# Final-tile pipelining, PE warm-up, early bias seeding of the accumulators, and the binary-input check moved from VectorE to TensorE

A Trainium2 kernel in raw Bass, reviewed for correctness before it was run.

## The reference

~~~python
import numpy as np
import jax
import jax.numpy as jnp
def _softmax(x, axis=-1):
    return jax.nn.softmax(x, axis=axis)
def _gelu(x):
    return jax.nn.gelu(x, approximate=True)
def _silu(x):
    return jax.nn.silu(x)
def _sigmoid(x):
    return jax.nn.sigmoid(x)
def _layernorm(x, axis=-1, eps=1e-05):
    m = jnp.mean(x, axis=axis, keepdims=True)
    v = jnp.var(x, axis=axis, keepdims=True)
    return (x - m) / jnp.sqrt(v + eps)
def _scatter_add(tgt, idx, src, axis=0):
    return tgt.at[idx].add(src)
def _segment_sum(src, seg, n):
    return jax.ops.segment_sum(src, seg, n)
kernel_name = 'mk_rec_standalone_d1_rec_r8_546657'
def setup_inputs(seed: int=0):
    np.random.seed(seed)
    _w = jnp.asarray
    def _rec_inputs():
        import jax
        import jax.numpy as jnp
        _rk = jax.random.key(seed)
        r_x = jax.random.randint(jax.random.fold_in(_rk, 1), (512, 6250), 0, 2, jnp.int32)
        return r_x
    r_x = _rec_inputs()
    def _L0_rec_setup():
        import jax, jax.numpy as jnp
        import numpy as np
        B, VOCAB, F = (512, 6250, 64)
        key = jax.random.key(seed)
        k1, k2 = jax.random.split(key, 2)
        x = jax.random.randint(k1, (B, VOCAB), 0, 2, dtype=jnp.int32)
        V = jax.random.normal(k2, (VOCAB, F), dtype=jnp.float32) * 0.05
        bias = jnp.zeros((VOCAB, 1), dtype=jnp.float32)
        g_bias = jnp.zeros((), dtype=jnp.float32)
        return {'x': x, 'V': V, 'bias': bias, 'g_bias': g_bias}
    _L0_rec_all = _L0_rec_setup()
    _L0_rec_in = {k: v for k, v in _L0_rec_all.items() if k in ('V', 'bias', 'g_bias')}
    del _L0_rec_all
    return {'r_x': r_x, 'L0_rec_V': _L0_rec_in['V'], 'L0_rec_bias': _L0_rec_in['bias'], 'L0_rec_g_bias': _L0_rec_in['g_bias']}
def reference(r_x, L0_rec_V, L0_rec_bias, L0_rec_g_bias):
    import jax
    import jax.numpy as jnp
    def _L0_rec_ref(x, V, bias, g_bias):
        import jax, jax.numpy as jnp
        import numpy as np
        B, VOCAB, F = (512, 6250, 64)
        xf = x.astype(V.dtype)
        xv = xf @ V
        sum_sq = jnp.sum(xv * xv, axis=-1)
        sq_sum = xf @ jnp.sum(V * V, axis=-1)
        second_order = 0.5 * (sum_sq - sq_sum)
        linear = g_bias + xf @ bias
        return linear + second_order[:, None]
    y = _L0_rec_ref(r_x, L0_rec_V, L0_rec_bias, L0_rec_g_bias)
    return y
_drawn_inputs = setup_inputs
def setup_inputs(seed=0):
    import zlib
    import numpy as np
    out = dict(_drawn_inputs(seed))
    spreads = {'L0_rec_bias': (0.0, 0.1)}
    factors = {}
    for name, (base, spread) in spreads.items():
        noise = np.random.default_rng([zlib.crc32(name.encode()), seed]).standard_normal(out[name].shape)
        drawn = base * np.exp(spread * noise) if base else spread * noise
        out[name] = jnp.asarray(drawn.astype(out[name].dtype))
    for name, factor in factors.items():
        out[name] = (out[name] * factor).astype(out[name].dtype)
    return out
~~~

## The kernel before

This version passed the check below.

~~~python
import concourse.bass as bass
from concourse import mybir
from contextlib import ExitStack
def factorization_machine(nc, x, V, bias, g_bias, out):
    fp32 = mybir.dt.float32
    bf16 = mybir.dt.bfloat16
    fp8 = mybir.dt.float8e4
    i32 = mybir.dt.int32
    u32 = mybir.dt.uint32
    ALU = mybir.AluOpType
    ACT = mybir.ActivationFunctionType
    AX = mybir.AxisListType
    B, K = x.shape
    F = V.shape[1]
    P = 128
    S = 32
    QUAD = 4
    W = QUAD * S
    NQ = P // S
    T = B // P
    GT = P // S
    G = B // S
    NC = -(-K // P)
    ND = NC // QUAD
    Q = NC * S
    QW = Q // QUAD
    OVER = NQ * Q - K
    START = [i * Q for i in range(NQ - 1)] + [K - Q]
    assert NC == QUAD * ND + 1 and OVER < S and T == QUAD
    E = F + 1
    PARTS = 3
    STRIDE = F + 2
    TOP_BITS = 0xC0C0C0C0
    PAIR = 2
    J = PAIR * QUAD
    W2 = PAIR * W
    NS = ND // PAIR
    PIECES = [(t, d, d + 6) for t in range(T - 1) for d in (0, 6)] + [(T - 1, 0, 6), (T - 1, 6, 10), (T - 1, 10, ND)]
    FIRST_PIECE = [2 * t for t in range(T)]
    TURNS = []
    for k, (t, d0, d1) in enumerate(PIECES):
        for s in range(d0 // PAIR, d1 // PAIR, 3):
            end = min(s + 3, d1 // PAIR)
            TURNS += [(k, t, s, end, [h]) for h in range(PAIR)]
    LAST_TURN = [max(u for u, turn in enumerate(TURNS) if turn[1] == t) for t in range(T)]
    ODD_BEHIND = LAST_TURN[:T - 1] + [LAST_TURN[T - 2] + 2]
    V_LOADS = [(0, 4), (4, 8), (8, 12)]
    HALVES = [(t, ND) for t in range(T - 1)] + [(T - 1, 6)]
    NP = ND // 2
    NL = len(V_LOADS)
    def chunks(d0, d1):
        return QUAD * d0, QUAD * d1 + (d1 == ND)
    ctx = ExitStack()
    with ctx:
        def sb(name, shape, dt):
            return ctx.enter_context(nc.sbuf_tensor(name, shape, dt))
        def ps(name, shape):
            return ctx.enter_context(nc.psum_tensor(name, shape, fp32))
        def sem(name):
            return ctx.enter_context(nc.semaphore(name))
        x_all = sb("x_all", [P, G * Q], i32)
        x_words = x_all[:, 0:G * QW].bitcast(u32).rearrange("p (t g w) -> p t g w", t=T, g=GT)
        x_turned = x_all[:, G * QW:G * QW + T * ND * P].bitcast(u32).rearrange("p (t d b) -> p t d b", t=T, d=ND)
        x_in = x_all[:, :].rearrange("p (g l) -> p g l", g=G)
        odd_cast = sb("odd_cast", [P, T, GT, S], bf16)
        odd_turned = sb("odd_turned", [P, T, GT, S], bf16)
        v_in = sb("v_in", [P, NC, F], fp32)
        v_rest = sb("v_rest", [P, NC, F], fp32)
        v_sq = sb("v_sq", [P, NC, F], fp32)
        wall = sb("wall", [P, NC, PARTS, STRIDE], bf16)
        bias_in = sb("bias_in", [P, W2], fp32)
        bias_turned = sb("bias_turned", [P, J, S], fp32)
        bias_odd = sb("bias_odd", [P, S], fp32)
        w_sum = sb("w_sum", [P, NC], fp32)
        w_all = sb("w_all", [P, NC], fp32)
        w_rest = sb("w_rest", [P, NC], fp32)
        ones = sb("ones", [P, P], fp32)
        g_in = sb("g_in", [1, 1], fp32)
        table_in = sb("table_in", [P, 1], fp32)
        xv = sb("xv", [P, T, E], fp32)
        xv_sq = sb("xv_sq", [P, F], fp32)
        y_sb = sb("y_sb", [P, T], fp32)
        seen = sb("seen", [P, GT * S * PAIR], u32)
        foreign = sb("foreign", [P, 5], fp32)
        foreign_any = sb("foreign_any", [P, 1], fp32)
        quarters = sb("quarters", [P, 4], fp32)
        minus_half = sb("minus_half", [P, 1], fp32)
        from_half = sb("from_half", [P, 4], fp32)
        general = sb("general", [1, 1], i32)
        scratch = v_sq[:, :, :].rearrange("p n f -> p (n f)")
        gen_float = scratch[:, 0:B].rearrange("p (g c) -> p g c", g=G)
        gen_turned = scratch[:, B:2 * B]
        gen_weights = scratch[:, 2 * B:2 * B + E]
        gen_sum = scratch[:, 3 * B:3 * B + T * E]
        squares = scratch.bitcast(bf16).rearrange("p (g l) -> p g l", g=GT)
        xv_ps = [ps(f"xv_ps{t}", [P, PARTS, E]) for t in range(T)]
        foreign_ps = ps("foreign_ps", [1, 1])
        gen_ps = ps("gen_ps", [P, T * E])
        g_ps = ps("g_ps", [P, 1])
        x_landed = [sem(f"x_landed{k}") for k in range(len(PIECES))]
        v_landed = [sem(f"v_landed{n}") for n in range(NL)]
        bias_landed = sem("bias_landed")
        g_landed = sem("g_landed")
        bias_cleared = sem("bias_cleared")
        overlap_cleared = sem("overlap_cleared")
        bias_cut = sem("bias_cut")
        quarters_set = sem("quarters_set")
        foreign_found = sem("foreign_found")
        consts_set = sem("consts_set")
        table_loaded = sem("table_loaded")
        bias_turned_ready = sem("bias_turned_ready")
        high_placed = sem("high_placed")
        rest_ready = sem("rest_ready")
        mid_placed = sem("mid_placed")
        low_placed = sem("low_placed")
        v_squared = sem("v_squared")
        v_summed = sem("v_summed")
        w_ready = sem("w_ready")
        w_rest_ready = sem("w_rest_ready")
        w_placed = sem("w_placed")
        odd_cast_ready = sem("odd_cast_ready")
        odd_turned_ready = sem("odd_turned_ready")
        x_turned_ready = sem("x_turned_ready")
        x_seen = sem("x_seen")
        masked = sem("masked")
        multiplied = sem("multiplied")
        xv_ready = sem("xv_ready")
        y_ready = sem("y_ready")
        foreign_ready = sem("foreign_ready")
        half_squared = sem("half_squared")
        foreign_summed = sem("foreign_summed")
        general_ready = sem("general_ready")
        out_done = sem("out_done")
        gen_x_landed = sem("gen_x_landed")
        gen_float_ready = sem("gen_float_ready")
        gen_turned_ready = sem("gen_turned_ready")
        gen_weights_ready = sem("gen_weights_ready")
        gen_multiplied = sem("gen_multiplied")
        gen_added = sem("gen_added")
        g_spread = sem("g_spread")
        g_added = sem("g_added")
        V_COUNT = [16 * (NQ + (NQ if n == NL - 1 else 0)) for n in range(NL)]
        def load_v(queue, n, quarters):
            d0, d1 = V_LOADS[n]
            for i in quarters:
                queue.dma_start(
                    v_in[S * i:S * i + S, QUAD * d0:QUAD * d1, :].rearrange("c (s j) f -> c s (j f)", j=J),
                    V[START[i] + S + d0 * W:START[i] + S + d1 * W, :].rearrange("(s c j) f -> c s (j f)", c=S, j=J)
                ).then_inc(v_landed[n], 16)
        def load_x(queue, k):
            t, d0, d1 = PIECES[k]
            lo, hi = (S + d0 * W if d0 else 0), S + d1 * W
            rows = x.rearrange("(g r m) l -> m r g l", r=S, m=T)[t]
            for i in range(NQ):
                queue.dma_start(x_words[S * i:S * i + S, t, :, lo // QUAD:hi // QUAD].bitcast(fp8),
                                rows[:, :, START[i] + lo:START[i] + hi]).then_inc(x_landed[k], 16)
        def gen_steps(loop, step):
            with loop(0, NS) as s:
                for j in range(J):
                    step(s * J + j, x_in[:, :, bass.ds(s * W2 + S, W2)].rearrange("p g (c j) -> p j g c", j=J)[:, j],
                         s * J + j)
            step(NC - 1, x_in[:, :, 0:S], NC - 1)
        def halves(words):
            return words.bitcast(bf16).rearrange("p (e h) -> p h e", h=2)[:, 1]
        def v_part(tile, n):
            a, b = chunks(2 * n, 2 * n + 2)
            return tile[:, a:b, :]
        def upper(tile, n):
            a, b = chunks(2 * n, 2 * n + 2)
            return tile[:, a:b, :].bitcast(bf16).rearrange("p n (f h) -> p h n f", h=2)[:, 1]
        def placed(n, part):
            a, b = chunks(2 * n, 2 * n + 2)
            return wall[:, a:b, part, 0:F]
        block = ctx.enter_context(nc.Block())
        @block.sync
        def _(sp):
            for n in range(NL):
                load_v(sp, n, (0, 1))
            sp.wait_ge(bias_cleared, 1)
            sp.dma_start(bias_in[0:1, W2 - S:W2], bias[0:S, :].rearrange("l o -> o l")).then_inc(bias_landed, 16)
            sp.dma_start(bias_in[1:1 + NS, :], bias[S:Q, :].rearrange("(s l) o -> s (l o)", l=W2)
                         ).then_inc(bias_landed, 16)
            for i in range(1, NQ):
                sp.dma_start(bias_in[S * i:S * i + 1 + NS, :],
                             bias[START[i] + S - W2:START[i] + Q, :].rearrange("(s l) o -> s (l o)", l=W2)
                             ).then_inc(bias_landed, 16)
            sp.dma_start(g_in[:, :], g_bias.rearrange("(a b) -> a b", b=1)).then_inc(g_landed, 16)
            for i in range(NQ):
                sp.dma_start(v_in[S * i:S * i + S, NC - 1, :], V[START[i]:START[i] + S, :]).then_inc(v_landed[NL - 1], 16)
            y_out = out.rearrange("(p m) o -> p (m o)", m=T)
            sp.wait_ge(y_ready, T)
            sp.dma_start(y_out, y_sb[:, :]).then_inc(out_done, 16)
            sp.wait_ge(general_ready, 1)
            with sp.If(sp.value_load(general[0:1, 0:1], min_val=0, max_val=1) > 0):
                for m in range(T):
                    rows = x.rearrange("(g r m) l -> m r g l", r=S, m=T)[m]
                    for i in range(NQ):
                        sp.dma_start(x_in[S * i:S * i + S, GT * m:GT * m + GT, :],
                                     rows[:, :, START[i]:START[i] + Q]).then_inc(gen_x_landed, 16)
                sp.wait_ge(y_ready, 2 * T)
                sp.dma_start(y_out, y_sb[:, :]).then_inc(out_done, 16)
                sp.wait_ge(out_done, 32)
            sp.wait_ge(out_done, 16)
        @block.gpsimd
        def _(pool):
            def place_low(n):
                pool.wait_ge(rest_ready, n + 1)
                nc.gpsimd.tensor_tensor(placed(n, 2), v_part(v_rest, n), upper(v_rest, n), ALU.subtract
                                        ).then_inc(low_placed, 1)
            def cast_odd(t):
                pool.wait_ge(x_landed[FIRST_PIECE[t]], 16 * NQ)
                nc.gpsimd.tensor_copy(odd_cast[:, t, :, :], x_words[:, t, :, 0:S // QUAD].bitcast(fp8)).then_inc(odd_cast_ready, 1)
            load_x(pool, 0)
            load_x(pool, 1)
            load_x(pool, 2)
            place_low(0)
            place_low(1)
            load_x(pool, 3)
            place_low(2)
            place_low(3)
            load_x(pool, 4)
            place_low(4)
            place_low(5)
            cast_odd(0)
            load_x(pool, 5)
            cast_odd(1)
            load_x(pool, 6)
            load_x(pool, 7)
            load_x(pool, 8)
            cast_odd(2)
            cast_odd(3)
        @block.scalar
        def _(act):
            for n in range(NL):
                load_v(act, n, (2, 3))
            act.wait_ge(consts_set, 2)
            nc.scalar.activation(table_in[:, :], ones[:, 0:1], ACT.Square).then_inc(table_loaded, 1)
            def square_and_place_high(n):
                act.wait_ge(v_landed[n // 2], V_COUNT[n // 2])
                if n == NP - 1:
                    act.wait_ge(overlap_cleared, 1)
                nc.scalar.activation(v_part(v_sq, n), v_part(v_in, n), ACT.Square).then_inc(v_squared, 1)
                nc.scalar.copy(placed(n, 0), upper(v_in, n)).then_inc(high_placed, 1)
            def place_mid(n):
                act.wait_ge(rest_ready, n + 1)
                nc.scalar.copy(placed(n, 1), upper(v_rest, n)).then_inc(mid_placed, 1)
            def place_w(n):
                a, b = chunks(*V_LOADS[n])
                act.wait_ge(w_ready, n + 1 + (n == NL - 1))
                nc.scalar.copy(wall[:, a:b, 0, F], halves(w_all[:, a:b])).then_inc(w_placed, 1)
                act.wait_ge(w_rest_ready, n + 1)
                nc.scalar.copy(wall[:, a:b, 1, F], halves(w_rest[:, a:b])).then_inc(w_placed, 1)
            def check(n):
                t, d1 = HALVES[n]
                for k in range(FIRST_PIECE[t], FIRST_PIECE[t] + d1 // 6):
                    act.wait_ge(x_landed[k], 16 * NQ)
                if n:
                    act.wait_ge(half_squared, n)
                words = x_words[:, t, :, 0:(S + d1 * W) // QUAD]
                nc.scalar.activation(squares[:, :, 0:S + d1 * W], words.bitcast(fp8), ACT.Square, bias=minus_half[:, 0:1],
                                     accum_out=from_half[:, n:n + 1]).then_inc(half_squared, 1)
            for n in range(NL):
                square_and_place_high(2 * n)
                square_and_place_high(2 * n + 1)
                place_mid(2 * n)
                place_mid(2 * n + 1)
                if n == 1:
                    place_w(0)
                if n:
                    place_w(n)
            act.wait_ge(v_summed, NP)
            for n in range(len(HALVES)):
                check(n)
            act.wait_ge(general_ready, 1)
            with act.If(act.value_load(general[0:1, 0:1], min_val=0, max_val=1) > 0):
                def step(n, entries, chunk):
                    act.wait_ge(gen_turned_ready, n + 1)
                    nc.scalar.copy(gen_float, entries).then_inc(gen_float_ready, 1)
                act.wait_ge(gen_x_landed, 16 * NQ * T)
                gen_steps(act.Fori, step)
        @block.vector
        def _(dve):
            nc.vector.memset(bias_in[:, :], 0.0).then_inc(bias_cleared, 1)
            nc.vector.memset(ones[:, :], 1.0).then_inc(consts_set, 1)
            nc.vector.memset(minus_half[:, :], -0.5).then_inc(consts_set, 1)
            for n, (t, d1) in enumerate(HALVES):
                nc.vector.memset(quarters[:, n:n + 1], 0.25 * GT * (S + d1 * W)).then_inc(quarters_set, 1)
            def keep_rest(n):
                dve.wait_ge(v_landed[n // 2], V_COUNT[n // 2])
                if n == NP - 1:
                    dve.wait_ge(overlap_cleared, 1)
                nc.vector.tensor_tensor(v_part(v_rest, n), v_part(v_in, n), upper(v_in, n), ALU.subtract
                                        ).then_inc(rest_ready, 1)
            def sum_squares(n):
                a, b = chunks(2 * n, 2 * n + 2)
                dve.wait_ge(v_squared, n + 1)
                nc.vector.tensor_reduce(w_sum[:, a:b], v_sq[:, a:b, :], AX.X, ALU.add).then_inc(v_summed, 1)
            def weigh(n):
                d0, d1 = V_LOADS[n]
                a, b = chunks(d0, d1)
                if n == 0:
                    dve.wait_ge(bias_turned_ready, 2)
                quads = slice(QUAD * d0, QUAD * d1)
                dve.wait_ge(v_summed, 2 * n + 2)
                if n == NL - 1:
                    nc.vector.scalar_tensor_tensor(w_all[:, NC - 1:NC], w_sum[:, NC - 1:NC], -0.5, bias_odd[:, 0:1],
                                                   ALU.mult, ALU.add).then_inc(w_ready, 1)
                nc.vector.scalar_tensor_tensor(w_all[:, quads].rearrange("p (s j) -> p s j", j=J),
                                               w_sum[:, quads].rearrange("p (s j) -> p s j", j=J), -0.5,
                                               bias_turned[:, :, 1 + d0 // PAIR:1 + d1 // PAIR].rearrange("p j s -> p s j"),
                                               ALU.mult, ALU.add).then_inc(w_ready, 1)
                dve.wait_ge(w_ready, n + 1 + (n == NL - 1))
                nc.vector.tensor_tensor(w_rest[:, a:b], w_all[:, a:b], halves(w_all[:, a:b]), ALU.subtract
                                        ).then_inc(w_rest_ready, 1)
                dve.wait_ge(w_rest_ready, n + 1)
                nc.vector.tensor_tensor(wall[:, a:b, 2, F], w_rest[:, a:b], halves(w_rest[:, a:b]), ALU.subtract
                                        ).then_inc(w_placed, 1)
            def part_words(t, s0, s1):
                return x_words[:, t, :, (S + s0 * W2) // QUAD:(S + s1 * W2) // QUAD]
            def turn(u):
                k, t, s0, s1, words = TURNS[u]
                dve.wait_ge(x_landed[k], 16 * NQ)
                turned = x_turned[:, t, PAIR * s0:PAIR * s1, :].rearrange("p (s d) (g r) -> p d s g r", d=PAIR, r=S)
                entries = part_words(t, s0, s1).rearrange("p g (s c d) -> p d s g c", c=S, d=PAIR)
                nc.vector.transpose(turned[:, words[0]], entries[:, words[0]]).then_inc(x_turned_ready, 1)
            def turn_odd(t):
                dve.wait_ge(odd_cast_ready, t + 1)
                nc.vector.transpose(odd_turned[:, t, :, :], odd_cast[:, t, :, :]).then_inc(odd_turned_ready, 1)
            def combine(t):
                dve.wait_ge(multiplied, t + 1)
                nc.vector.tensor_reduce(xv[:, t, :], xv_ps[t][:, :, :].rearrange("p k e -> p e k"), AX.X, ALU.add
                                        ).then_inc(xv_ready, 1)
                dve.wait_ge(xv_ready, t + 1)
                if t:
                    dve.wait_ge(y_ready, t)
                nc.vector.tensor_tensor_reduce(xv_sq[:, :], xv[:, t, 0:F], xv[:, t, 0:F], 0.5, xv[:, t, F:E],
                                               ALU.mult, ALU.add, y_sb[:, t:t + 1]).then_inc(y_ready, 1)
            last_quarter = S * (NQ - 1)
            keep_rest(0)
            keep_rest(1)
            sum_squares(0)
            sum_squares(1)
            keep_rest(2)
            keep_rest(3)
            sum_squares(2)
            sum_squares(3)
            dve.wait_ge(bias_landed, 16 * (NQ + 1))
            nc.vector.memset(bias_in[last_quarter:last_quarter + 1, W2 - S:W2 - S + OVER], 0.0
                             ).then_inc(bias_cut, 1)
            dve.wait_ge(bias_cut, 1)
            nc.vector.transpose(bias_odd[:, :], bias_in[:, W2 - S:W2]).then_inc(bias_turned_ready, 1)
            nc.vector.transpose(bias_turned[:, :, :], bias_in[:, :].rearrange("p (c j) -> p j c", j=J)
                                ).then_inc(bias_turned_ready, 1)
            weigh(0)
            weigh(1)
            dve.wait_ge(v_landed[NL - 1], V_COUNT[NL - 1])
            nc.vector.memset(v_in[last_quarter:last_quarter + OVER, NC - 1, :], 0.0).then_inc(overlap_cleared, 1)
            keep_rest(4)
            keep_rest(5)
            sum_squares(4)
            sum_squares(5)
            weigh(2)
            for t in range(T - 1):
                first = 4 * t
                turn(first)
                turn(first + 1)
                turn(first + 2)
                turn(first + 3)
                turn_odd(t)
                if t:
                    combine(t - 1)
            first = 4 * (T - 1)
            turn(first)
            turn(first + 1)
            turn_odd(T - 1)
            combine(T - 2)
            turn(first + 2)
            turn(first + 3)
            groups = seen[:, :].rearrange("p (g c) -> p g c", g=GT)
            nc.vector.tensor_tensor(groups, part_words(T - 1, 3, 4), part_words(T - 1, 4, 5), ALU.bitwise_or).then_inc(x_seen, 1)
            dve.wait_ge(x_seen, 1)
            nc.vector.tensor_scalar(seen[:, :], seen[:, :], TOP_BITS, None, ALU.bitwise_and).then_inc(masked, 1)
            turn(first + 4)
            turn(first + 5)
            dve.wait_ge(masked, 1)
            nc.vector.scalar_tensor_tensor(groups, part_words(T - 1, 5, 6), TOP_BITS, groups, ALU.bitwise_and, ALU.bitwise_or
                                           ).then_inc(x_seen, 1)
            dve.wait_ge(x_seen, 2)
            nc.vector.tensor_reduce(foreign[:, 4:5], seen[:, :], AX.X, ALU.max).then_inc(foreign_found, 1)
            dve.wait_ge(half_squared, len(HALVES))
            dve.wait_ge(quarters_set, len(HALVES))
            nc.vector.tensor_tensor(foreign[:, 0:4], from_half[:, :], quarters[:, :], ALU.not_equal).then_inc(foreign_found, 1)
            dve.wait_ge(foreign_found, 2)
            nc.vector.tensor_reduce(foreign_any[:, :], foreign[:, :], AX.X, ALU.add).then_inc(foreign_ready, 1)
            combine(T - 1)
            dve.wait_ge(foreign_summed, 1)
            nc.vector.tensor_scalar(general[0:1, 0:1], foreign_ps[0:1, 0:1], 0.0, None, ALU.is_gt).then_inc(general_ready, 1)
            dve.wait_ge(general_ready, 1)
            with dve.If(dve.value_load(general[0:1, 0:1], min_val=0, max_val=1) > 0):
                dve.sem_inc(gen_turned_ready, 1)
                nc.vector.memset(gen_sum, 0.0).then_inc(gen_added, 1)
                dve.wait_ge(gen_added, 1)
                def step(n, entries, chunk):
                    dve.wait_ge(gen_float_ready, n + 1)
                    nc.vector.transpose(gen_turned.rearrange("p (g r) -> p g r", g=G),
                                        gen_float).then_inc(gen_turned_ready, 1)
                    nc.vector.tensor_copy(gen_weights[:, 0:F], v_in[:, bass.ds(chunk, 1), :].rearrange("p n f -> p (n f)")
                                          ).then_inc(gen_weights_ready, 1)
                    nc.vector.tensor_copy(gen_weights[:, F:E], w_all[:, bass.ds(chunk, 1)]).then_inc(gen_weights_ready, 1)
                    dve.wait_ge(gen_multiplied, n + 1)
                    nc.vector.tensor_tensor(gen_sum, gen_sum, gen_ps[:, :], ALU.add).then_inc(gen_added, 1)
                    dve.wait_ge(gen_added, n + 2)
                gen_steps(dve.Fori, step)
                dve.wait_ge(g_spread, 1)
                dve.wait_ge(out_done, 16)
                sums = gen_sum.rearrange("p (t e) -> p t e", t=T)
                nc.vector.tensor_scalar(sums[:, :, F], sums[:, :, F], g_ps[:, 0:1], None, ALU.add).then_inc(g_added, 1)
                dve.wait_ge(g_added, 1)
                for t in range(T):
                    dve.wait_ge(y_ready, T + t)
                    nc.vector.tensor_tensor_reduce(xv_sq[:, :], sums[:, t, 0:F], sums[:, t, 0:F], 0.5, sums[:, t, F:E],
                                                   ALU.mult, ALU.add, y_sb[:, t:t + 1]).then_inc(y_ready, 1)
        @block.tensor
        def _(pe):
            pe.wait_ge(consts_set, 2)
            pe.wait_ge(g_landed, 16)
            nc.tensor.matmul(g_ps[:, 0:1], ones[0:1, :], g_in[0:1, 0:1], start=True, stop=True).then_inc(g_spread, 1)
            for u, (k, t, s0, s1, words) in enumerate(TURNS):
                if t == 0:
                    pe.wait_ge(high_placed, s1)
                    pe.wait_ge(mid_placed, s1)
                    pe.wait_ge(low_placed, s1)
                    pe.wait_ge(w_placed, PARTS * -(-s1 // 2))
                pe.wait_ge(x_turned_ready, u + 1)
                for d in [PAIR * s + word for s in range(s0, s1) for word in words]:
                    rows = x_turned[:, t, d, :].bitcast(fp8).rearrange("p (b q) -> p q b", q=QUAD)
                    for q in range(QUAD):
                        last = nc.tensor.matmul(xv_ps[t][:, :, :], rows[:, q, :], wall[:, QUAD * d + q, :, 0:E],
                                                start=(d + q == 0), stop=(u == LAST_TURN[T - 1] and d == ND - 1 and q == QUAD - 1))
                if u == ODD_BEHIND[t]:
                    pe.wait_ge(odd_turned_ready, t + 1)
                    nc.tensor.matmul(xv_ps[t][:, :, :], odd_turned[:, t, :, :].rearrange("p g r -> p (g r)"),
                                     wall[:, NC - 1, :, 0:E], start=False, stop=False)
                    last = nc.tensor.matmul(xv_ps[t][:, 0, F:E], ones[0:1, :], g_in[0:1, 0:1], start=False, stop=(t < T - 1))
                if u == LAST_TURN[t]:
                    last.then_inc(multiplied, 1)
            pe.wait_ge(foreign_ready, 1)
            nc.tensor.matmul(foreign_ps[0:1, 0:1], foreign_any[:, :], ones[:, 0:1], start=True, stop=True
                             ).then_inc(foreign_summed, 1)
            pe.wait_ge(general_ready, 1)
            with pe.If(pe.value_load(general[0:1, 0:1], min_val=0, max_val=1) > 0):
                def step(n, entries, chunk):
                    pe.wait_ge(gen_turned_ready, n + 2)
                    pe.wait_ge(gen_weights_ready, n * 2 + 2)
                    pe.wait_ge(gen_added, n + 1)
                    for t in range(T):
                        last = nc.tensor.matmul(gen_ps[:, t * E:t * E + E], gen_turned[:, t * P:t * P + P], gen_weights,
                                                start=True, stop=True)
                    last.then_inc(gen_multiplied, 1)
                gen_steps(pe.Fori, step)
_INS = ['r_x', 'L0_rec_V', 'L0_rec_bias', 'L0_rec_g_bias']
_OUTS = [((512, 1), 'float32')]
def kernel(**inputs):
    import numpy as _np
    import concourse.bacc as _bacc
    from concourse import mybir as _mybir
    from concourse.bass_utils import run_bass_kernel_spmd as _run
    nc = _bacc.Bacc("TRN2", target_bir_lowering=False, num_devices=1)
    arrays, args = {}, []
    for name in _INS:
        a = _np.ascontiguousarray(inputs[name])
        arrays[f"in_{name}_dram"] = a
        args.append(nc.dram_tensor(f"in_{name}_dram", a.shape, _mybir.dt.from_np(a.dtype), kind="ExternalInput").ap())
    for i, (shape, dtype) in enumerate(_OUTS):
        dt = _mybir.dt.from_np(_np.dtype(dtype))
        args.append(nc.dram_tensor(f"out_{i}_dram", shape, dt, kind="ExternalOutput").ap())
    factorization_machine(nc, *args)
    r = _run(nc, [arrays], core_ids=[0])
    got = tuple(r.results[0][f"out_{i}_dram"] for i in range(len(_OUTS)))
    return got[0]
~~~

## The change

The rewrite shortens the tail and warms TensorE before the main matmuls. The first piece of the last batch tile is turned in finer steps. The global bias now opens all four accumulation groups from a zero-padded row, and ten matmuls of ones into a spare PSUM bank run once the first weights are placed. The test that every input is 0 or 1 becomes one total: ScalarE's squared distances from one half and VectorE's masked-bits maximum are summed by TensorE in PSUM and compared with a single exact constant.

~~~diff
--- before.py
+++ after.py
@@ -38,15 +38,17 @@
     PIECES = [(t, d, d + 6) for t in range(T - 1) for d in (0, 6)] + [(T - 1, 0, 6), (T - 1, 6, 10), (T - 1, 10, ND)]
     FIRST_PIECE = [2 * t for t in range(T)]
     TURNS = []
     for k, (t, d0, d1) in enumerate(PIECES):
-        for s in range(d0 // PAIR, d1 // PAIR, 3):
-            end = min(s + 3, d1 // PAIR)
+        cuts = [0, 1, 3] if (t, d0) == (T - 1, 0) else list(range(d0 // PAIR, d1 // PAIR, 3)) + [d1 // PAIR]
+        for s, end in zip(cuts, cuts[1:]):
             TURNS += [(k, t, s, end, [h]) for h in range(PAIR)]
     LAST_TURN = [max(u for u, turn in enumerate(TURNS) if turn[1] == t) for t in range(T)]
-    ODD_BEHIND = LAST_TURN[:T - 1] + [LAST_TURN[T - 2] + 2]
+    ODD_BEHIND = LAST_TURN[:T - 1] + [LAST_TURN[T - 2] + 4]
     V_LOADS = [(0, 4), (4, 8), (8, 12)]
-    HALVES = [(t, ND) for t in range(T - 1)] + [(T - 1, 6)]
+    CHECKS = [(0, 0, ND, [0, 1]), (1, 0, ND, [2, 3]), (2, 0, 6, [4]), (2, 6, ND, [5]), (T - 1, 0, 6, [6]), (T - 1, 10, ND, [8])]
+    CHECKED = sum(W * (d1 - d0) + (S if d0 == 0 else 0) for _, d0, d1, _ in CHECKS)
+    WARM_UP = 10
     NP = ND // 2
     NL = len(V_LOADS)
     def chunks(d0, d1):
         return QUAD * d0, QUAD * d1 + (d1 == ND)
@@ -74,19 +76,17 @@
         w_sum = sb("w_sum", [P, NC], fp32)
         w_all = sb("w_all", [P, NC], fp32)
         w_rest = sb("w_rest", [P, NC], fp32)
         ones = sb("ones", [P, P], fp32)
-        g_in = sb("g_in", [1, 1], fp32)
+        g_in = sb("g_in", [1, PARTS, E], fp32)
         table_in = sb("table_in", [P, 1], fp32)
         xv = sb("xv", [P, T, E], fp32)
         xv_sq = sb("xv_sq", [P, F], fp32)
         y_sb = sb("y_sb", [P, T], fp32)
         seen = sb("seen", [P, GT * S * PAIR], u32)
-        foreign = sb("foreign", [P, 5], fp32)
-        foreign_any = sb("foreign_any", [P, 1], fp32)
-        quarters = sb("quarters", [P, 4], fp32)
+        seen_any = sb("seen_any", [P, 1], fp32)
         minus_half = sb("minus_half", [P, 1], fp32)
-        from_half = sb("from_half", [P, 4], fp32)
+        from_half = sb("from_half", [P, len(CHECKS)], fp32)
         general = sb("general", [1, 1], i32)
         scratch = v_sq[:, :, :].rearrange("p n f -> p (n f)")
         gen_float = scratch[:, 0:B].rearrange("p (g c) -> p g c", g=G)
         gen_turned = scratch[:, B:2 * B]
@@ -103,10 +103,9 @@
         g_landed = sem("g_landed")
         bias_cleared = sem("bias_cleared")
         overlap_cleared = sem("overlap_cleared")
         bias_cut = sem("bias_cut")
-        quarters_set = sem("quarters_set")
-        foreign_found = sem("foreign_found")
+        g_cleared = sem("g_cleared")
         consts_set = sem("consts_set")
         table_loaded = sem("table_loaded")
         bias_turned_ready = sem("bias_turned_ready")
         high_placed = sem("high_placed")
@@ -125,9 +124,9 @@
         masked = sem("masked")
         multiplied = sem("multiplied")
         xv_ready = sem("xv_ready")
         y_ready = sem("y_ready")
-        foreign_ready = sem("foreign_ready")
+        seen_ready = sem("seen_ready")
         half_squared = sem("half_squared")
         foreign_summed = sem("foreign_summed")
         general_ready = sem("general_ready")
         out_done = sem("out_done")
@@ -183,9 +182,10 @@
             for i in range(1, NQ):
                 sp.dma_start(bias_in[S * i:S * i + 1 + NS, :],
                              bias[START[i] + S - W2:START[i] + Q, :].rearrange("(s l) o -> s (l o)", l=W2)
                              ).then_inc(bias_landed, 16)
-            sp.dma_start(g_in[:, :], g_bias.rearrange("(a b) -> a b", b=1)).then_inc(g_landed, 16)
+            sp.wait_ge(g_cleared, 1)
+            sp.dma_start(g_in[:, 0, F:E], g_bias.rearrange("(a b) -> a b", b=1)).then_inc(g_landed, 16)
             for i in range(NQ):
                 sp.dma_start(v_in[S * i:S * i + S, NC - 1, :], V[START[i]:START[i] + S, :]).then_inc(v_landed[NL - 1], 16)
             y_out = out.rearrange("(p m) o -> p (m o)", m=T)
             sp.wait_ge(y_ready, T)
@@ -250,16 +250,16 @@
                 nc.scalar.copy(wall[:, a:b, 0, F], halves(w_all[:, a:b])).then_inc(w_placed, 1)
                 act.wait_ge(w_rest_ready, n + 1)
                 nc.scalar.copy(wall[:, a:b, 1, F], halves(w_rest[:, a:b])).then_inc(w_placed, 1)
             def check(n):
-                t, d1 = HALVES[n]
-                for k in range(FIRST_PIECE[t], FIRST_PIECE[t] + d1 // 6):
+                t, d0, d1, pieces = CHECKS[n]
+                lo, hi = (S + d0 * W if d0 else 0), S + d1 * W
+                for k in pieces:
                     act.wait_ge(x_landed[k], 16 * NQ)
                 if n:
                     act.wait_ge(half_squared, n)
-                words = x_words[:, t, :, 0:(S + d1 * W) // QUAD]
-                nc.scalar.activation(squares[:, :, 0:S + d1 * W], words.bitcast(fp8), ACT.Square, bias=minus_half[:, 0:1],
-                                     accum_out=from_half[:, n:n + 1]).then_inc(half_squared, 1)
+                nc.scalar.activation(squares[:, :, lo:hi], x_words[:, t, :, lo // QUAD:hi // QUAD].bitcast(fp8), ACT.Square,
+                                     bias=minus_half[:, 0:1], accum_out=from_half[:, n:n + 1]).then_inc(half_squared, 1)
             for n in range(NL):
                 square_and_place_high(2 * n)
                 square_and_place_high(2 * n + 1)
                 place_mid(2 * n)
@@ -268,9 +268,9 @@
                     place_w(0)
                 if n:
                     place_w(n)
             act.wait_ge(v_summed, NP)
-            for n in range(len(HALVES)):
+            for n in range(len(CHECKS)):
                 check(n)
             act.wait_ge(general_ready, 1)
             with act.If(act.value_load(general[0:1, 0:1], min_val=0, max_val=1) > 0):
                 def step(n, entries, chunk):
@@ -282,10 +282,9 @@
         def _(dve):
             nc.vector.memset(bias_in[:, :], 0.0).then_inc(bias_cleared, 1)
             nc.vector.memset(ones[:, :], 1.0).then_inc(consts_set, 1)
             nc.vector.memset(minus_half[:, :], -0.5).then_inc(consts_set, 1)
-            for n, (t, d1) in enumerate(HALVES):
-                nc.vector.memset(quarters[:, n:n + 1], 0.25 * GT * (S + d1 * W)).then_inc(quarters_set, 1)
+            nc.vector.memset(g_in[:, :, :], 0.0).then_inc(g_cleared, 1)
             def keep_rest(n):
                 dve.wait_ge(v_landed[n // 2], V_COUNT[n // 2])
                 if n == NP - 1:
                     dve.wait_ge(overlap_cleared, 1)
@@ -369,33 +368,26 @@
                 turn_odd(t)
                 if t:
                     combine(t - 1)
             first = 4 * (T - 1)
-            turn(first)
-            turn(first + 1)
+            for u in range(first, first + 4):
+                turn(u)
             turn_odd(T - 1)
             combine(T - 2)
-            turn(first + 2)
-            turn(first + 3)
+            turn(first + 4)
+            turn(first + 5)
             groups = seen[:, :].rearrange("p (g c) -> p g c", g=GT)
             nc.vector.tensor_tensor(groups, part_words(T - 1, 3, 4), part_words(T - 1, 4, 5), ALU.bitwise_or).then_inc(x_seen, 1)
             dve.wait_ge(x_seen, 1)
             nc.vector.tensor_scalar(seen[:, :], seen[:, :], TOP_BITS, None, ALU.bitwise_and).then_inc(masked, 1)
-            turn(first + 4)
-            turn(first + 5)
+            turn(first + 6)
+            turn(first + 7)
             dve.wait_ge(masked, 1)
-            nc.vector.scalar_tensor_tensor(groups, part_words(T - 1, 5, 6), TOP_BITS, groups, ALU.bitwise_and, ALU.bitwise_or
-                                           ).then_inc(x_seen, 1)
-            dve.wait_ge(x_seen, 2)
-            nc.vector.tensor_reduce(foreign[:, 4:5], seen[:, :], AX.X, ALU.max).then_inc(foreign_found, 1)
-            dve.wait_ge(half_squared, len(HALVES))
-            dve.wait_ge(quarters_set, len(HALVES))
-            nc.vector.tensor_tensor(foreign[:, 0:4], from_half[:, :], quarters[:, :], ALU.not_equal).then_inc(foreign_found, 1)
-            dve.wait_ge(foreign_found, 2)
-            nc.vector.tensor_reduce(foreign_any[:, :], foreign[:, :], AX.X, ALU.add).then_inc(foreign_ready, 1)
+            nc.vector.tensor_reduce(seen_any[:, :], seen[:, :], AX.X, ALU.max).then_inc(seen_ready, 1)
             combine(T - 1)
             dve.wait_ge(foreign_summed, 1)
-            nc.vector.tensor_scalar(general[0:1, 0:1], foreign_ps[0:1, 0:1], 0.0, None, ALU.is_gt).then_inc(general_ready, 1)
+            nc.vector.tensor_scalar(general[0:1, 0:1], foreign_ps[0:1, 0:1], 0.25 * P * GT * CHECKED, None, ALU.not_equal
+                                    ).then_inc(general_ready, 1)
             dve.wait_ge(general_ready, 1)
             with dve.If(dve.value_load(general[0:1, 0:1], min_val=0, max_val=1) > 0):
                 dve.sem_inc(gen_turned_ready, 1)
                 nc.vector.memset(gen_sum, 0.0).then_inc(gen_added, 1)
@@ -423,9 +415,14 @@
         @block.tensor
         def _(pe):
             pe.wait_ge(consts_set, 2)
             pe.wait_ge(g_landed, 16)
-            nc.tensor.matmul(g_ps[:, 0:1], ones[0:1, :], g_in[0:1, 0:1], start=True, stop=True).then_inc(g_spread, 1)
+            nc.tensor.matmul(g_ps[:, 0:1], ones[0:1, :], g_in[0:1, 0, F:E], start=True, stop=True).then_inc(g_spread, 1)
+            for t in range(T):
+                nc.tensor.matmul(xv_ps[t][:, :, :], ones[0:1, :], g_in[0:1, :, :], start=True, stop=False)
+            pe.wait_ge(w_placed, PARTS)
+            for _ in range(WARM_UP):
+                nc.tensor.matmul(gen_ps[:, 0:P], ones[:, :], ones[:, :], start=True, stop=True)
             for u, (k, t, s0, s1, words) in enumerate(TURNS):
                 if t == 0:
                     pe.wait_ge(high_placed, s1)
                     pe.wait_ge(mid_placed, s1)
@@ -435,19 +432,22 @@
                 for d in [PAIR * s + word for s in range(s0, s1) for word in words]:
                     rows = x_turned[:, t, d, :].bitcast(fp8).rearrange("p (b q) -> p q b", q=QUAD)
                     for q in range(QUAD):
                         last = nc.tensor.matmul(xv_ps[t][:, :, :], rows[:, q, :], wall[:, QUAD * d + q, :, 0:E],
-                                                start=(d + q == 0), stop=(u == LAST_TURN[T - 1] and d == ND - 1 and q == QUAD - 1))
+                                                start=False, stop=(u == LAST_TURN[T - 1] and d == ND - 1 and q == QUAD - 1))
                 if u == ODD_BEHIND[t]:
                     pe.wait_ge(odd_turned_ready, t + 1)
-                    nc.tensor.matmul(xv_ps[t][:, :, :], odd_turned[:, t, :, :].rearrange("p g r -> p (g r)"),
-                                     wall[:, NC - 1, :, 0:E], start=False, stop=False)
-                    last = nc.tensor.matmul(xv_ps[t][:, 0, F:E], ones[0:1, :], g_in[0:1, 0:1], start=False, stop=(t < T - 1))
+                    last = nc.tensor.matmul(xv_ps[t][:, :, :], odd_turned[:, t, :, :].rearrange("p g r -> p (g r)"),
+                                     wall[:, NC - 1, :, 0:E], start=False, stop=(t < T - 1))
                 if u == LAST_TURN[t]:
                     last.then_inc(multiplied, 1)
-            pe.wait_ge(foreign_ready, 1)
-            nc.tensor.matmul(foreign_ps[0:1, 0:1], foreign_any[:, :], ones[:, 0:1], start=True, stop=True
-                             ).then_inc(foreign_summed, 1)
+            pe.wait_ge(seen_ready, 1)
+            nc.tensor.matmul(foreign_ps[0:1, 0:1], seen_any[:, :], ones[:, 0:1], start=True, stop=False)
+            for n in range(len(CHECKS)):
+                pe.wait_ge(half_squared, n + 1)
+                last = nc.tensor.matmul(foreign_ps[0:1, 0:1], from_half[:, n:n + 1], ones[:, 0:1], start=False,
+                                        stop=(n == len(CHECKS) - 1))
+            last.then_inc(foreign_summed, 1)
             pe.wait_ge(general_ready, 1)
             with pe.If(pe.value_load(general[0:1, 0:1], min_val=0, max_val=1) > 0):
                 def step(n, entries, chunk):
                     pe.wait_ge(gen_turned_ready, n + 2)
~~~

## The check

The check is the build for the chip, then a run in the instruction-level simulator with its race detector on. The run must end, and the outputs must be finite and agree with the reference within bounds. The ways it can end:

A. it passes
B. a data race: two accesses to the same memory (SBUF, PSUM or DRAM) that nothing orders, a PSUM bank conflict among them
C. a semaphore race: a wait that different increments can meet, or an increment or clear that is not ordered with a wait and can change what the wait sees
D. deadlock or hang: instructions wait on each other for ever, whether the build finds the cycle, the simulator stops, or the run times out
E. NaN or inf turns up in an output or on the way
F. wrong values: finite, but they differ from the reference by more than the check allows
G. a read of memory that was never written or still holds another tile's data, or an access out of bounds
H. the build refuses the kernel: no space, an operand or instruction that the hardware rules do not allow, or a check of the builder such as low-precision accumulation
I. the chip stops the program with an error

## The review, before the run

**Semaphore counts, `w_placed`.** This place deserves the least trust. The new line is `pe.wait_ge(w_placed, PARTS)`, a wait for 3. Two engines increment this semaphore. Each `weigh(n)` on VectorE adds 1, and each `place_w(n)` on ScalarE adds 2.

The older waits are for 6 and 9. Nine is the total. Six is exact for this reason:
- `weigh(2)` follows `sum_squares(5)`, which needs `v_squared >= 6`.
- ScalarE issues that sixth square only after `place_w(0)` and `place_w(1)`.
- `place_w(2)` needs `w_ready >= 4`, which comes from `weigh(2)`.

So no third-group increment can stand in for an earlier one.

Three has no such guard. VectorE runs `weigh(0)` and `weigh(1)` back to back. `weigh(1)` waits only on `v_summed >= 4` and its own steps. `v_summed` rests on `v_squared >= 4`, which ScalarE raises before `place_w(0)`. Nothing orders the `w_placed` increment of `weigh(1)` against the two from `place_w(0)`.

The value 3 can therefore be {weigh 0, both place_w 0 copies} or {weigh 0, weigh 1, first place_w 0 copy}. The two sets are a few short instructions apart in time. No data hangs on this wait, because the warm-up reads only `ones`, and the real turns wait again for 6 and 9. The wait is still ambiguous, and a detector of semaphore races looks for exactly that.

**Other semaphores.**
- `half_squared` has six ScalarE increments against waits 1 to 6, all from one engine.
- `seen_ready`, `g_cleared`, `g_landed` and `foreign_summed` are single events.
- `x_landed[k]` is waited at its full 64.
- `multiplied` gets four increments.

**Turns.** There are 20, and VectorE issues them in order 0 to 19, so `x_turned_ready >= u + 1` is exact. `LAST_TURN` is [3, 7, 11, 19] and `ODD_BEHIND[3]` is 15. `turn_odd(3)` follows turn 15 and precedes `combine(2)`, which needs only PE turn 11. No cycle appears. The cuts 0-1, 1-3, 3-5 and 5-6 cover all twelve d of tile 3.

**PSUM.** Four groups are now open at once. If two `xv_ps` tensors shared a bank, a later `start=True` would clear the earlier one's written bits; the Trainium skill's PSUM page gives the region as the whole 2 KiB bank. The old kernel read one `xv_ps` in `combine` while TensorE wrote the next. A shared bank would already have collided there, so neighbouring tiles are in separate banks. Seven tensors fit eight banks. The seed covers all 3 × 65 columns, so every later `start=False` adds. The warm-up writes `gen_ps`, which nothing reads outside the general path.

**`g_in`.** The memset comes first, then `sp.wait_ge(g_cleared, 1)`, the DMA into `[0, 0, F]`, and TensorE behind `g_landed`. The row is fully written and ordered. The bias enters part 0 only, once per tile.

**The input check.** `CHECKED` is 1568 + 1568 + 800 + 768 + 800 + 256 = 5760. The constant is 0.25 · 128 · 4 · 5760 = 737280, exact in fp32. For integers (x − 0.5)² is at least 0.25, so positive errors cannot cancel. Piece 7 is covered by `seen`, whose smallest nonzero value is 64. Piece 8 has moved to ScalarE with `x_landed[8]`. The slices 800:1568 and 1312:1568 divide by four and match the loads. `squares` reuses `v_sq` only after `v_summed >= NP`.

**VectorE hazards.** The OR, the in-place mask and the maximum are separated by `x_seen` and `masked`. `combine` is unchanged.

**Build.** There are no leftover uses of `HALVES`, `quarters` or `foreign`. The K=1 fp32 matmul and the `[P,1]` by `[P,1]` matmul were already in use. SBUF barely changes.

Chances: A 0.19, B 0.03, C 0.70, D 0.01, E 0.01, F 0.02, G 0.01, H 0.02, I 0.01.
Forecast: C.

## The result

The version failed with a semaphore race.

~~~text
SemaphoreRace: DVE (I-383) increments semaphore 129:w_placed from 4 to 5 and is not ordered after PE (I-684)'s wait for it >= 3, which can be met by Activation (I-195) (incremented it to 1), Activation (I-197) (incremented it to 3) and also by Activation (I-195) (incremented it to 1) and this update: on hardware the wait may pass after either.
~~~

## The repair

A later version passed the same check. Against the failing version:

~~~diff
--- before.py
+++ after.py
@@ -47,7 +47,7 @@
     V_LOADS = [(0, 4), (4, 8), (8, 12)]
     CHECKS = [(0, 0, ND, [0, 1]), (1, 0, ND, [2, 3]), (2, 0, 6, [4]), (2, 6, ND, [5]), (T - 1, 0, 6, [6]), (T - 1, 10, ND, [8])]
     CHECKED = sum(W * (d1 - d0) + (S if d0 == 0 else 0) for _, d0, d1, _ in CHECKS)
-    WARM_UP = 10
+    WARM_UP = 16
     NP = ND // 2
     NL = len(V_LOADS)
     def chunks(d0, d1):
@@ -419,7 +419,7 @@
             nc.tensor.matmul(g_ps[:, 0:1], ones[0:1, :], g_in[0:1, 0, F:E], start=True, stop=True).then_inc(g_spread, 1)
             for t in range(T):
                 nc.tensor.matmul(xv_ps[t][:, :, :], ones[0:1, :], g_in[0:1, :, :], start=True, stop=False)
-            pe.wait_ge(w_placed, PARTS)
+            pe.wait_ge(mid_placed, 4)
             for _ in range(WARM_UP):
                 nc.tensor.matmul(gen_ps[:, 0:P], ones[:, :], ones[:, :], start=True, stop=True)
             for u, (k, t, s0, s1, words) in enumerate(TURNS):
~~~

## Which parts matter

Each of these was run through the same check:

- only the part of the repair at lines 50 to 50 (from `WARM_UP = 10`) of the failing version: failed with a semaphore race, as before
- only the part of the repair at lines 422 to 422 (from `pe.wait_ge(w_placed, PARTS)`) of the failing version: passed the check

## Why

The fault is the new TensorE line `pe.wait_ge(w_placed, PARTS)`, a wait for 3 on a semaphore that two engines increment.

For each group, VectorE's `weigh(n)` adds 1 to `w_placed` and ScalarE's `place_w(n)` adds 2. A count of 3 looks like "the first group is placed", but a sum says nothing about which increments it holds.

The code orders them as follows:
- On VectorE, `weigh(0)` and `weigh(1)` stand back to back.
- `weigh(1)` waits for `v_summed` at 4 and for its own `w_ready` and `w_rest_ready`. It never waits on `w_placed` or on anything raised by `place_w(0)`.
- The squares behind `v_summed` at 4 need `v_squared` at 4, and ScalarE raises that before it reaches `place_w(0)`.

So once `weigh(0)` has released the copies, VectorE's second increment and ScalarE's copies run with no order between them.

The tool's message fits this arithmetic. In the simulated run, I-195 brought the semaphore to 1 and I-197 brought it to 3. Reading the code, these are the two copies of `place_w(0)`, with the increment of `weigh(0)` between them making 2. The step to 4 is then the first copy of `place_w(1)`.

I-383, VectorE's step from 4 to 5, is the increment of `weigh(1)`. It cannot be that of `weigh(2)`. That one follows `sum_squares(5)`, which needs the sixth square, and ScalarE issues the sixth square only after all four copies of groups 0 and 1. By then the count is at least 6.

On another schedule, I-195, the increment of `weigh(0)` and that of `weigh(1)` make 3 before I-197. The wait can be met by two different sets, and that is what the checker refuses.

The waits for 6 and 9 on the same semaphore are free of this. Six can only mean both groups whole, because neither `weigh(2)` nor `place_w(2)`, which waits for a `w_ready` count that `weigh(2)` completes, can add before then, and 9 is the total. Both waits stand in the version before the change and in the repaired one, and both versions passed.

In the repair, `pe.wait_ge(mid_placed, 4)` removes the fault. `mid_placed` is incremented only by `place_mid` on ScalarE, once per call and in program order, so the value 4 has one meaning. This cures the ambiguity rather than hiding it, since the wait that several sets could meet is gone. The new point comes earlier, because `place_mid(3)` stands just before `place_w(0)` on ScalarE. That costs no correctness: the warm-up reads only `ones`, and the turns of tile 0 wait again for `high_placed`, `mid_placed`, `low_placed` and `w_placed`.

The change of `WARM_UP` from 10 to 16 has nothing to do with the fault. Alone, it failed with the same kind of race. The wait alone passed.

The runs do not show whether the warm-up gains any time, or whether the larger count suits the earlier start.

## On a chip

By the code, the ambiguity would do no harm to data on a chip: the wait only decides when the warm-up starts, its matmuls read `ones` and write `gen_ps`, and the real turns wait for 6 and 9 afterwards. The start of the warm-up could shift a little from run to run. No chip run is shown.

## The review in hindsight

The forecast was right, and the step that decided it was to ask which increments can add up to 3 instead of whether 3 is reached. The review named {weigh 0, weigh 1, first place_w 0 copy} as the second set that meets the wait, and the tool's "Activation (I-195) (incremented it to 1) and this update" describes that set.

It also tested the waits for 6 and 9 on the same semaphore and found the order that makes them exact. That kept it from treating every shared semaphore as suspect, and it isolated the one new line. It separated harmless data from an ambiguous wait and did not let the first excuse the second. The runs of the repair's parts bear it out: changing only that line was enough.

## What to carry to other kernels

When a change adds a wait at an intermediate value on a semaphore that several engines increment, list every set of increments that could reach that value. Where the increments are equal, as here, the wait is sound only if each increment outside the intended set is ordered after it, or after the whole set. That larger waits on the same semaphore pass proves nothing about a smaller one, and the checker objects even if the guarded work needs none of the data. If the wait only sets a start time, use a semaphore raised by one engine in program order.
